# A change to a kernel

A Trainium2 kernel in raw Bass. Each change is traced through the code before it is run; then its result is given, and at the end why.

## The inputs

From the reference program:

~~~python
kernel_name = 'mk_xattn_seq_d4_seqx_r8_4c3444'
~~~

The reference program's inputs, by name, type and shape:

~~~text
x: float32 [8, 128, 256]
ctx_2048: float32 [8, 128, 256]
mask_BxS2_ik0: int32 [8, 128]
mask_BxS2_bf1: bool [8, 128]
mask_Bx1x2048_bf1: bool [8, 1, 256]
L0_xattn_Wqkv0: float32 [3072, 128]
L0_xattn_Wqkv1: float32 [3072, 128]
L0_xattn_Winj0: float32 [3072, 128]
L0_xattn_Winj1: float32 [3072, 128]
L0_xattn_Wo: float32 [128, 1024]
L0_xattn_bo: float32 [128]
L0_xattn_r_w_bias: float32 [16, 64]
L1_xattn_q_w: float32 [256, 256]
L1_xattn_q_b: float32 [256]
L1_xattn_kv_w: float32 [256, 512]
L1_xattn_kv_b: float32 [512]
L1_xattn_out_w: float32 [256, 256]
L1_xattn_out_b: float32 [256]
L1_xattn_postnorm_w: float32 [256]
L1_xattn_mlp_w1: float32 [256, 1024]
L1_xattn_mlp_b1: float32 [1024]
L1_xattn_mlp_w2: float32 [1024, 256]
L1_xattn_mlp_b2: float32 [256]
L2_xattn_ln1_w: float32 [256]
L2_xattn_ln1_b: float32 [256]
L2_xattn_q_w: float32 [256, 256]
L2_xattn_q_b: float32 [256]
L2_xattn_k_w: float32 [256, 256]
L2_xattn_k_b: float32 [256]
L2_xattn_v_w: float32 [256, 256]
L2_xattn_v_b: float32 [256]
L2_xattn_cproj_w: float32 [256, 256]
L2_xattn_cproj_b: float32 [256]
L2_xattn_ln2_w: float32 [256]
L2_xattn_ln2_b: float32 [256]
L2_xattn_fc_w: float32 [256, 1024]
L2_xattn_fc_b: float32 [1024]
L2_xattn_proj_w: float32 [1024, 256]
L2_xattn_proj_b: float32 [256]
L3_xattn_Wq: float32 [128, 128]
L3_xattn_bq: float32 [128]
L3_xattn_Wk: float32 [128, 128]
L3_xattn_bk: float32 [128]
L3_xattn_Wv: float32 [128, 128]
L3_xattn_bv: float32 [128]
~~~

## The kernel

This version passes the check below. Parts that the changes do not touch are left out, as marked.

~~~python
from contextlib import ExitStack
import concourse.bass as bass
from concourse import mybir
from concourse.alu_op_type import AluOpType as ALU
F32 = mybir.dt.float32
BF16 = mybir.dt.bfloat16
I32 = mybir.dt.int32
U8 = mybir.dt.uint8
ACT = mybir.ActivationFunctionType
AX_X = mybir.AxisListType.X
P = 128
B = 8
D = 256
NH = 16
HG = 4
NG = NH // HG
NQKV = 3 * NH * 64
NEG = -(2.0 ** 100)
GELU_C = 0.7978845608028654
# ... lines 20 to 31 stand in the diff
SC_BASE = {0: 0, 1: 16, 2: 24, 3: 28}
# ... lines 33 to 42 stand in the diff
BODY = ["wo", "kp0", "kp1", "kp2", "q1", "k1", "v1", "v1c", "qp0", "o1", "qp1", "oT", "vp0", "m0", "m1", "k2",
        "vp1", "w2", "qp2", "v2", "yT", "vp2", "q2", "kp3", "o2", "k3", "yT2", "v3", "n0", "n1", "vp3", "w4",
        "q3", "qp3"]
LAST = [u for u in BODY if u not in PROJ]
TAKEN = {"wo": ("x0", 1, 1),
         "q1": ("Qx", 12, 4), "k1": ("K1", 1, 1), "v1": ("V1", 2, 1), "v1c": ("V1", 2, 2), "o1": ("xa", 2, 1), "oT": ("oT", 3, 1),
         "m0": ("X", 4, 1), "m1": ("X", 4, 2), "k2": ("K2", 1, 1), "w2": ("x1", 1, 1), "yT": ("oT", 3, 2),
         "q2": ("Qx", 12, 8), "v2": ("V2", 1, 1), "o2": ("xa", 2, 2), "k3": ("K3", 1, 1),
         "yT2": ("oT", 3, 3), "n0": ("X", 4, 3), "n1": ("X", 4, 4), "v3": ("v3", 1, 1), "w4": ("x3", 1, 1),
         "q3": ("Qx", 12, 12)}
TAKEN.update({u: ({"q": "Q0", "k": "K0", "v": "V0"}[u[0]], 4, int(u[-1]) + 1) for u in PROJ})
def build(nc, z_in, ctxT_in, ctx_in, mask1, mask2, mask3, w0, wo, w1qk, w1v, w1o, w1a, w1b,
          w2qkv, w2o, w2a, w2b, w3, cols_in, rows_in, ident_in, hmask_in, sel_in, out):
    with ExitStack() as stack:
        def sb(name, shape, dt=F32):
            return stack.enter_context(nc.sbuf_tensor(name, shape, dt))
# ... lines 59 to 62 left out
        MX = [ps(f"MX{i}") for i in range(2)]
        SC = [ps(f"SC{i}") for i in range(2)]
        PV = [ps(f"PV{i}") for i in range(2)]
        GP = [ps(f"GP{i}") for i in range(2)]
        W0 = sb("W0", [P, 6, 4, 512])
        WO = sb("WO", [P, 8, P])
        W1QK = sb("W1QK", [P, 2, 2, D])
        W1V = sb("W1V", [P, 2, D])
        W1O = sb("W1O", [P, NG, D])
        W2QKV = sb("W2QKV", [P, 3, 2, D])
        W2O = sb("W2O", [P, NG, D])
        WA = sb("WA", [P, 2, 1024])
        WB = sb("WB", [P, 8, D])
        W3 = sb("W3", [P, 3, P])
        cols = sb("cols", [P, NCOLS])
        rows = sb("rows", [P, NROWS])
        ident = sb("ident", [P, P])
# ... lines 80 to 89 stand in the diff
        X, T, G = (work[:, 1024 * i:1024 * i + 1024] for i in range(3))
        zP = sb("zP", [P, D])
        uP = sb("uP", [P, D])
        zR = sb("zR", [P, D])
        uC = sb("uC", [P, D])
# ... lines 95 to 98 left out
        Qb = sb("Qb", [P, 2, HG, D], BF16)
# ... lines 100 to 102 left out
        mx = sb("mx", [P, 2, 2, HG])
        nm = sb("nm", [P, 2, 2, 8], BF16)
        nmT = sb("nmT", [P, 2, D], BF16)
        U3 = sb("U3", [P, NG, D])
        x0, lat, junk, rec = (U3[:, i, :] for i in range(4))
        K1 = sb("K1", [P, 2, D])
        K1b = sb("K1b", [P, 2, D], BF16)
        V1 = sb("V1", [P, 2, NH, 32])
        K2 = sb("K2", [P, 2, P])
        K2b = sb("K2b", [P, 2, P], BF16)
        V2 = sb("V2", [P, NH, 32])
        K3 = sb("K3", [P, D])
        K3b = sb("K3b", [P, D], BF16)
# ... lines 116 to 121 left out
        xa = sb("xa", [P, D])
        xb = sb("xb", [P, D])
        oT = sb("oT", [P, 2, P])
        x1 = sb("x1", [P, D])
        x3 = x1
        stat = sb("stat", [P, 16])
# ... lines 128 to 144 left out
        scratch = nc.dram_tensor("scratch", [P, NG, D], F32, kind="Internal").ap()
        def col(name, i=0):
            return cols[:, COLS[name][0] + i:COLS[name][0] + i + 1]
        def colrange(name, a, b):
            return cols[:, COLS[name][0] + a:COLS[name][0] + b]
        def row(name):
            return rows[:, ROWS[name][0]:ROWS[name][0] + ROWS[name][1]]
# ... lines 152 to 155 left out
        const_p, const_v = sem("const_p"), sem("const_v")
# ... lines 157 to 159 left out
        mx_done, s_hi, nm_ready, nmT_ready, p_ready, ps_ready = (
            sem(n) for n in ("mx_done", "s_hi", "nm_ready", "nmT_ready", "p_ready", "ps_ready"))
        (s_Q0, s_Qb, s_K0, s_V0, s_A0, s_x0, s_x0T, s_var0, s_pow0, s_latT, s_lat, s_hT, s_Qx, s_K1, s_K1b, s_V1, s_K2,
         s_K2b, s_V2, s_K3, s_K3b, s_v3, s_V3, s_Ax, s_U3) = (sem("s_" + n) for n in (
             "Q0", "Qb", "K0", "V0", "A0", "x0", "x0T", "var0", "pow0", "latT", "lat", "hT", "Qx", "K1", "K1b", "V1", "K2",
             "K2b", "V2", "K3", "K3b", "v3", "V3", "Ax", "U3"))
        (s_res1, s_res2, s_xa, s_ssq, s_var, s_pow, s_xb, s_oT, s_X, s_sq, s_T, s_th, s_G, s_x1, s_x3) = (
            sem("s_" + n) for n in ("res1", "res2", "xa", "ssq", "var", "pow", "xb", "oT", "X", "sq", "T", "th",
# ... lines 168 to 176 left out
        class Order:
            def __init__(self, names, base, b):
                self.names, self.base, self.b = names, base, b
            def at(self, name):
# ... lines 181 to 193 left out
        by_tile = {"x0": s_x0,  "Qx": s_Qx, "K1": s_K1, "V1": s_V1,
                   "xa": s_xa, "oT": s_oT, "X": s_X, "K2": s_K2, "x1": s_x1, "V2": s_V2, "K3": s_K3,
                   "v3": s_v3, "x3": s_x3, "Q0": s_Q0, "K0": s_K0, "V0": s_V0}
        def order_of(b):
            return Order(LAST if is_last(b) else BODY, b * (len(BODY) // 2) + len(PROJ) // 2, b)
        prologue = Order(PROJ, 0, None)
        def mx_bank_taken(b, n):
# ... lines 201 to 207 stand in the diff
            if m < 8:
                return s_A0, 8 * k + m + 1
            if m < PV_BASE[1]:
                return (s_hT, k + 1) if m == 8 else (s_lat, k + 1)
# ... lines 212 to 218 left out
        class Apart:
# ... lines 220 to 223 left out
            def wait(self, *waits):
# ... lines 225 to 227 left out
                self.eng.tensor_tensor(self.scratch, half[:], half[:], ALU.add).then_inc(self.s, 1)
# ... lines 229 to 231 left out
        class Chain:
# ... lines 233 to 236 left out
            def step(self, instruction, apart=None):
                instruction.then_inc(self.s, 1)
                self.n += 1
                if apart is not None:
                    apart.wait((self.s, self.b * self.per_batch + self.n))
                else:
# ... lines 243 to 248 stand in the diff
                return [h, h + 1], u % 2, D
            return list(range(HG * g, HG * g + HG)), u if L == 1 else 0, P
# ... lines 251 to 256 stand in the diff
            return before
        EARLY = {11: 2, 12: 2, 13: 1, 14: 1}
        def early_maxima(n):
            units = order_of_maxima(0)[-1]
            if n is None:
                return units
            at = sum(count for m, count in EARLY.items() if m < n)
            return units[at:at + EARLY.get(n, 0)]
# ... lines 265 to 272 left out
        def _(sp):
# ... lines 274 to 278 left out
            for i in range(6):
                sp.dma_start(W0[:, i], w0[i]).then_inc(ld_w0[i], 16)
                if i == 0:
# ... lines 282 to 284 left out
                    sp.dma_start(sel32, sel_in).then_inc(ld_par, 16)
            sp.dma_start(WO[:], wo).then_inc(ld_wo, 16)
            sp.dma_start(rows[:], rows_in.to_broadcast([P, NROWS])).then_inc(ld_rows, 16)
            for dst, src in ((W1QK, w1qk), (W1V, w1v), (W1O, w1o)):
                sp.dma_start(dst[:], src).then_inc(ld_w1, 16)
            load_mlp(w1a, w1b)
            for dst, src in ((W2QKV, w2qkv), (W2O, w2o)):
                sp.dma_start(dst[:], src).then_inc(ld_w2, 16)
# ... lines 293 to 296 left out
            def body(b):
# ... lines 298 to 318 left out
                sp.wait_ge(s_x1, b + 1)
# ... lines 320 to 326 left out
                for q in range(3):
                    for g in range(NG):
                        src = scratch.rearrange("(s r) g i -> g s r i", r=32)[g][:, 8 * q:8 * q + 8, :]
                        sp.dma_start(C3[32 * g:32 * g + 32, q, :], src).then_inc(ld_c3, 16)
# ... lines 331 to 334 left out
        def _(pe):
            def project(name, o, k):
# ... lines 337 to 342 left out
                if name[0] in "qk":
                    for c in range(2):
                        piece, at = divmod((2 * i + c + (8 if name[0] == "k" else 0)) * P, 512)
                        pe.wait_ge(ld_w0[piece], 16)
                        for s in range(2):
                            dst = GP[bank][:, c * D + s * P:c * D + s * P + P]
                            pe.matmul(dst, W0[:, piece, 2 * s, at:at + P], zP[:, s * P:s * P + P],
                                      start=True, stop=False)
                            mm = pe.matmul(dst, W0[:, piece, 2 * s + 1, at:at + P], uP[:, s * P:s * P + P],
                                           start=False, stop=True)
                else:
# ... lines 354 to 356 left out
                    mm = pe.matmul(GP[bank][:], uP[:, s * P:s * P + P], W0[:, 4 + w, 2 * s + 1, :],
                                   start=False, stop=True)
                mm.then_inc(gp_full[bank], 1)
            def maxima_pass(b, L, Kb, mrow, ready):
                steps = STEPS[L]
                halves = 2 if L in (0, 3) else 1
# ... lines 363 to 369 left out
                def maxima(g, u):
                    n = MX_UNITS.index((L, g, u))
                    dst = MX[n % 2]
                    wait(pe, *mx_bank_taken(b, n))
                    if mrow is not None:
                        keys = mrow.shape[1]
                        pe.matmul(dst[:].rearrange("p (a k) -> p a k", k=keys), sel[:, HG, :],
                                  mrow.unsqueeze(1).to_broadcast([P, 512 // keys, keys]), start=True, stop=False,
                                  skip_group_check=True)
                    if L in (0, 3):
                        parts = [(HG * g + u, s) for s in range(2)]
                    else:
                        per = HG // steps
                        parts = [(HG * g + per * u + j, 0) for j in range(per)]
                    w = 512 // len(parts)
                    for j, (h, s) in enumerate(parts):
                        mm = pe.matmul(dst[:, j * w:j * w + w], Qb[:, g % 2, h % HG, s * P:s * P + P], Kb(h),
                                       start=mrow is None, stop=True, skip_group_check=True)
                    mm.then_inc(mx_full[n % 2], 1)
                def shift_rows(g):
# ... lines 390 to 398 stand in the diff
                        shift_rows(g)
                    else:
                        if u == 0:
                            ready_group(g)
                        maxima(g, u)
                return make
            def attention(b, o, L, make, K, Qf, V, v_ready, between=None, beside=None, amid=None):
                steps = STEPS[L]
                def scores(g, u):
                    n = SC_BASE[L] + g * steps + u
# ... lines 409 to 419 stand in the diff
                def pv(g, u):
                    n = SC_BASE[L] + g * steps + u
                    heads, kc, w = unit_heads(L, g, u)
                    m = PV_BASE[L] + {0: 2 * g + u // 2, 3: g // 2}.get(L, g)
# ... lines 424 to 426 left out
                    at = w * (g % 2) if L == 3 else 0
                    for j, h in enumerate(heads):
                        if L == 0:
                            dst, v = PV[m % 2][64 * j:64 * j + 64, 0:D], V[:, kc, h * 64:h * 64 + 64]
                        else:
                            s = 32 * (h % HG)
                            dst, v = PV[m % 2][s:s + 32, at:at + w], V(h, kc)
                        mm = pe.matmul(dst, v, Pr[:, n % 4, j * w:j * w + w], start=(kc == 0),
                                       stop=(kc == 1 or L == 2), skip_group_check=True)
                    mm.then_inc(pv_done, 1)
                def denominator(c):
                    pe.wait_ge(ps_ready, 8 * b + c + 1)
                    for j in range(2):
                        mm = pe.matmul(PV[c % 2][64 * j:64 * j + 64, D:2 * D], ones[:],
                                       Psum[:, c % 2, j * D:j * D + D], start=True, stop=True,
                                       skip_group_check=True)
                    mm.then_inc(den_done, 1)
                def out_chunk(c):
# ... lines 445 to 449 left out
                    mm = pe.matmul(GP[bank][:, 0:D], WO[:, c, :], A0[:, c, :], start=(c == 0), stop=(c == 7),
                                   skip_group_check=True)
                    if c == 7:
                        mm.then_inc(gp_full[bank], 1)
# ... lines 454 to 483 left out
            def body(b):
# ... lines 485 to 495 left out
                def transpose_pair(name, src, ready):
                    g, full = begin(name, ready)
                    for c in range(2):
                        mm = pe.transpose(g[:, c * P:c * P + P], src[:, c * P:c * P + P], ident[:])
                    mm.then_inc(full, 1)
                def heads_T(name, W, rhs, width, *ready):
                    g, full = begin(name, *ready)
                    for m in range(2):
                        for c in range(2):
                            mm = pe.matmul(g[:, m * width:m * width + width], W[:, c, m * P:m * P + P], rhs(c),
                                           start=(c == 0), stop=(c == 1), skip_group_check=True)
                    mm.then_inc(full, 1)
                def slots_out(name, W, which):
                    g, full = begin(name)
                    for s in range(NG):
                        pe.wait_ge(s_Ax, 8 * b + 4 * which + s + 1)
                        mm = pe.matmul(g[:, 0:D], Ax[:, s, :], W[:, s, :], start=(s == 0), stop=(s == NG - 1))
                    mm.then_inc(full, 1)
                def mlp_in(name, *ready):
                    g, full = begin(name, *ready)
                    for j in range(4):
                        f = 4 * int(name[1]) + j
                        for c in range(2):
                            mm = pe.matmul(g[:, j * P:j * P + P], WA[:, c, f * P:f * P + P], oT[:, c, :],
                                           start=(c == 0), stop=(c == 1), skip_group_check=True)
                    mm.then_inc(full, 1)
                def mlp_out(name, which):
                    g, full = begin(name)
                    for f in range(8):
                        if f % 4 == 0:
                            pe.wait_ge(s_G, 4 * b + 2 * which + f // 4 + 1)
                        mm = pe.matmul(g[:, 0:D], G[:, f * P:f * P + P], WB[:, f, :], start=(f == 0), stop=(f == 7))
                    mm.then_inc(full, 1)
# ... lines 529 to 532 left out
                for c in range(2):
                    mm = pe.transpose(PV[0][:, c * P:c * P + P], x0[:, c * P:c * P + P], ident[:])
                mm.then_inc(s_x0T, 1)
# ... lines 536 to 538 left out
                def v1(name, kc):
                    g, full = begin(name)
                    for c in range(2):
                        mm = pe.matmul(g[:, 0:D], hT[:, c, kc * P:kc * P + P], W1V[:, c, :],
                                       start=(c == 0), stop=(c == 1))
                    mm.then_inc(full, 1)
                v1("v1", 1)
                def amid1():
                    wait(pe, *pv_bank_taken(b, 9))
                    for c in range(2):
                        mm = pe.transpose(PV[1][:, c * P:c * P + P], hT[:, c, P:D], ident[:])
                    mm.then_inc(s_latT, 1)
# ... lines 551 to 567 left out
                for c in range(2):
                    mm = pe.matmul(g[:, 0:D], hT[:, c, 0:P], W2QKV[:, 2, c, :], start=(c == 0), stop=(c == 1))
                mm.then_inc(full, 1)
# ... lines 571 to 582 left out
                for kc in range(2):
                    mm = pe.matmul(g[:, kc * P:kc * P + P], uC[:, kc * P:kc * P + P], W3[:, 2, :],
                                   start=True, stop=True, skip_group_check=True)
                mm.then_inc(full, 1)
# ... lines 587 to 600 left out
            pe.wait_ge(const_v, 1)
# ... lines 602 to 609 left out
        def _(act):
# ... lines 611 to 614 left out
            def project(name, o):
                g = take(o, name)
                i = int(name[-1])
                if name[0] == "k":
                    act.activation(K0[:, 2 * i:2 * i + 2, :].rearrange("p c l -> p (c l)"), g[:], ACT.Copy)\
                        .then_inc(s_K0, 1)
                else:
                    s, w = divmod(i, 2)
                    act.activation(V0[:, s, w * 512:w * 512 + 512], g[:], ACT.Copy).then_inc(s_V0, 1)
            def shift_rows(b, L, g):
# ... lines 625 to 631 stand in the diff
                k, j = (b - 1, j + 16) if j < 0 else (b, j)
                wait(act, mx_done, SC_N * k + SC_BASE[j // 4] + (j % 4 + 1) * STEPS[j // 4])
                dst = Qb[:, g % 2]
                if L == 0:
                    act.wait_ge(s_K0, 4 * b + g + 1)
                    act.activation(K0b[:, g % 2], K0[:, 2 * g:2 * g + 2, :], ACT.Copy)
                    act.wait_ge(s_Q0, 4 * b + g + 1)
                    src = Q0[:, HG * g:HG * g + HG, :]
                elif L == 3:
                    act.wait_ge(s_Qx, 12 * b + 9 + g)
                    src = Q3[:, HG * (g % 3):HG * (g % 3) + HG, :]
                else:
                    act.wait_ge(s_Qx, 12 * b + 4 * (L - 1) + g + 1)
                    dst, src = Qb[:, g % 2, :, 0:P], Q12[:, HG * g:HG * g + HG, :]
                act.activation(dst, src, ACT.Copy).then_inc(s_Qb, 1)
            def early(b):
                return [lambda: cast(b, 0, 0), lambda: cast(b, 0, 1), lambda: shift_rows(b, 0, 0)]
            def attention(b, L, scale, after=None, amid=None, filling=None):
                steps = STEPS[L]
                def exp(n):
                    kc = unit_heads(L, *divmod(n, steps))[1]
                    n += SC_BASE[L]
                    act.wait_ge(sc_full, SC_N * b + n + 1)
                    wait(act, pv_done, SC_N * b + n - 3)
                    if 4 <= n < 20:
                        act.wait_ge(ps_ready, 8 * b + (n - 4) // 2 + 1)
                    bias = {0: 0.0, 1: bcol[:, kc:kc + 1], 2: bcol[:, 2:3], 3: bcol[:, 3 + kc:4 + kc]}[L]
                    act.activation(Pr[:, n % 4, :], SC[n % 2][:], ACT.Exp, bias=bias, scale=scale)\
                        .then_inc(p_ready, 1)
                if L != 0:
                    cast(b, L, 0)
# ... lines 663 to 688 stand in the diff
                    act.activation(T[:, h], X[:, h], ACT.Square, scale=GELU_A ** 0.5).then_inc(s_sq, 1)
                between()
                for i in range(2):
# ... lines 692 to 712 stand in the diff
                if not is_first(b):
                    std3(b - 1)
                fill("kp0", "kp1", "kp2")
# ... lines 716 to 738 stand in the diff
                    wait(act, st_u3, 16 * b)
                    act.activation(U3[:, 2 * i:2 * i + 2, :].rearrange("p g i -> p (g i)"), PV[(PV_BASE[3] + i) % 2][:],
                                   ACT.Copy).then_inc(s_U3, 1)
                def after(n):
                    if n == 10:
                        sums(0)
                    if n in (8, 12, 14) and not is_last(b):
                        early(b + 1)[(8, 12, 14).index(n)]()
                attention(b, 3, 8.0 ** -0.5, after)
                sums(1)
                act.wait_ge(s_xm, b + 1)
                for i, (src, func) in enumerate(((xm, ACT.Copy), (xm, ACT.Square), (m3, ACT.Copy))):
                    act.activation(junk3, src[:], func, accum_out=stat[:, 4 + i:5 + i]).then_inc(s_nst, 1)
                    act.wait_ge(s_nst, 3 * b + i + 1)
            act.wait_ge(const_v, 1)
# ... lines 754 to 762 left out
        def _(dve):
            chain = Chain(dve, v_step, V_STEPS)
# ... lines 765 to 770 left out
            def project(name, o):
                g = take(o, name)
                i = int(name[-1])
                for r in range(2):
                    p = slice(64 * r, 64 * r + 64)
                    bias = colrange("rwb", 2 * i, 2 * i + 2)[p].unsqueeze(2).to_broadcast([64, 2, D])
                    ins = dve.tensor_tensor(Q0[p, 4 * i + r:4 * i + r + 3:2, :],
                                            g[p, :].rearrange("p (c l) -> p c l", c=2), bias, ALU.add)
                ins.then_inc(s_Q0, 1)
            def maxima(b, L, g, u):
                steps = STEPS[L]
                halves = 2 if L in (0, 3) else 1
                if u == "T":
                    return
                n = MX_UNITS.index((L, g, u))
# ... lines 786 to 801 stand in the diff
                    for g, u in order_of_maxima(L)[-1]:
                        if (g, u) == (0, "T"):
                            amid()
                        maxima(b, L, g, u)
                for n in range(NG * STEPS[L]):
                    for unit in order_of_maxima(L)[n]:
                        maxima(b, L, *unit)
                    if after_step:
                        after_step(n)
            def quotient0(b, c):
# ... lines 812 to 814 left out
                dve.tensor_tensor(A0[:, c, :], PV[c % 2][:, 0:D], rec, ALU.mult).then_inc(s_A0, 1)
            def quotient(b, L, g):
# ... lines 817 to 822 left out
                dve.tensor_tensor(Ax[:, g, :], bank, den, ALU.mult).then_inc(s_Ax, 1)
            def blocks12(o, name, bias):
                g = take(o, name)
                for i in range(NG):
                    dve.scalar_tensor_tensor(
# ... lines 828 to 831 left out
                        op0=ALU.add, op1=ALU.mult).then_inc(s_Qx, 1)
            def block3(b, o, i):
                g = take(o, "q3")
                at = HG * (i % 3)
                if i == 3:
                    dve.wait_ge(sc_full, SC_N * b + SC_BASE[3] + 4)
                dve.scalar_tensor_tensor(
                    out=Q3[:, at:at + HG, :], in0=g[:, 0:D].unsqueeze(1).to_broadcast([P, HG, D]),
                    scalar=col("bq"), in1=hmask[:, 8 + HG * i:8 + HG * i + HG].unsqueeze(2).to_broadcast([P, HG, D]),
                    op0=ALU.add, op1=ALU.mult).then_inc(s_Qx, 1)
            def mlp(b, o, names, bias, which):
                for i, name in enumerate(names):
                    g = take(o, name)
                    h = slice(512 * i, 512 * i + 512)
                    dve.tensor_tensor(X[:, h].rearrange("p (f k) -> p f k", k=P),
                                      g[:].rearrange("p (f k) -> p f k", k=P),
                                      colrange(bias, 4 * i, 4 * i + 4).unsqueeze(2).to_broadcast([P, 4, P]),
                                      ALU.add).then_inc(s_X, 1)
                for i in range(2):
                    h = slice(512 * i, 512 * i + 512)
                    dve.wait_ge(s_sq, 4 * b + 2 * which + i + 1)
                    dve.scalar_tensor_tensor(out=T[:, h], in0=T[:, h], scalar=1.0, in1=X[:, h], op0=ALU.add,
                                             op1=ALU.mult).then_inc(s_T, 1)
                for i in range(2):
                    h = slice(512 * i, 512 * i + 512)
# ... lines 857 to 872 stand in the diff
                ending.step(dve.reciprocal(C3[:, 2, :], C3[:, 2, :]))
                ending.step(dve.tensor_tensor(C3[:, 0, :], C3[:, 0, :], C3[:, 2, :], ALU.mult))
                ending.step(dve.tensor_tensor(C3[:, 1, :], C3[:, 1, :], C3[:, 2, :], ALU.mult))
                ending.step(dve.tensor_tensor(C3[:, 2, :], C3[:, 0, :], C3[:, 0, :], ALU.mult))
                ending.step(dve.tensor_tensor(C3[:, 1, :], C3[:, 1, :], C3[:, 2, :], ALU.subtract))
                dve.tensor_scalar(C3[:, 1, :], C3[:, 1, :], 0.0, None, ALU.max).then_inc(s_v, 1)
            def output3(b):
                dve.wait_ge(s_std, b + 1)
                dve.wait_ge(s_xn, b + 1)
                ending.step(dve.tensor_tensor(C3[:, 3, :], C3[:, 3, :], xn[:], ALU.mult))
                ending.step(dve.tensor_tensor(C3[:, 3, :], C3[:, 3, :], C3[:, 0, :], ALU.add))
                dve.tensor_tensor(C3[:, 3, :], C3[:, 3, :], m3[:], ALU.mult).then_inc(s_o3, 1)
                ending.end()
            def body(b):
# ... lines 887 to 900 left out
                def v1(name, kc):
                    g = take(o, name)
                    dve.tensor_tensor(V1[:, kc, :, 0:16], g[:, 0:D].rearrange("p (h d) -> p h d", d=16),
                                      row("vb1").rearrange("p (h d) -> p h d", d=16), ALU.add).then_inc(s_V1, 1)
# ... lines 905 to 909 left out
                dve.scalar_tensor_tensor(out=x0, in0=g[:, 0:D], scalar=col("bo"), in1=zR[:], op0=ALU.add,
                                         op1=ALU.add).then_inc(s_x0, 1)
                dve.wait_ge(s_x0T, b + 1)
                g = PV[0]
                for c in range(2):
                    ins = dve.bn_stats(stat0[:, 6 * c:6 * c + 6], g[:, c * P:c * P + P])
                chain.step(ins, apart)
                for c in range(2):
                    ins = dve.bn_aggr(stat0[:, 12 + 2 * c:14 + 2 * c], stat0[:, 6 * c:6 * c + 6])
                chain.step(ins)
                dve.tensor_scalar(stat0[:, 16:18], stat0[:, 13:16:2], 1e-5, None, ALU.add).then_inc(s_var0, 1)
                dve.wait_ge(s_pow0, b + 1)
                for c in range(2):
                    ins = dve.tensor_scalar(hT[:, c, P:D], g[:, c * P:c * P + P], stat0[:, 12 + 2 * c:13 + 2 * c],
                                            stat0[:, 18 + c:19 + c], ALU.subtract, ALU.mult)
                ins.then_inc(s_hT, 1)
# ... lines 926 to 932 left out
                attention(b, 1, steps1, lambda: (v1("v1c", 0), fill("qp0")))
# ... lines 934 to 936 left out
                dve.wait_ge(s_res1, 2 * b + 1)
                dve.tensor_tensor(xa[:], g[:, 0:D], res1[:], ALU.add).then_inc(s_xa, 1)
                dve.wait_ge(s_ssq, b + 1)
                dve.tensor_scalar(stat[:, 1:2], stat[:, 0:1], 1.0 / D, 1e-6, ALU.mult, ALU.add).then_inc(s_var, 1)
# ... lines 941 to 948 stand in the diff
                dve.scalar_tensor_tensor(out=x1[:], in0=g[:, 0:D], scalar=0.5, in1=res2[:], op0=ALU.mult,
                                         op1=ALU.add).then_inc(s_x1, 1)
                def meanwhile():
                    fill("qp2")
# ... lines 953 to 959 stand in the diff
                    quotient(b, 2, g)
# ... lines 961 to 967 stand in the diff
                                  .to_broadcast([P, 2, NH, 8]), ALU.add).then_inc(s_v3, 1)
                mlp(b, o, ("n0", "n1"), "fcb", 1)
                g = take(o, "w4")
                dve.wait_ge(s_res2, 2 * b + 2)
                dve.scalar_tensor_tensor(out=x3[:], in0=g[:, 0:D], scalar=0.5, in1=res2[:], op0=ALU.mult,
                                         op1=ALU.add).then_inc(s_x3, 1)
# ... lines 974 to 983 left out
                attention(b, 3, steps3, lambda: block3(b, o, 2))
                dve.wait_ge(s_nst, 3 * b + 3)
                dve.reciprocal(stat[:, 7:8], stat[:, 6:7]).then_inc(s_ninv, 1)
                chain.end()
                apart.end()
            dve.memset(Q0[:], 0.0)
            dve.memset(nmT[:], 0.0)
            dve.memset(V1[:], 1.0)
# ... lines 992 to 998 stand in the diff
            for unit in early_maxima(None):
                maxima(0, 0, *unit)
            dve.wait_ge(ld_rows, 16)
            every_batch(dve, body)
# ... lines 1003 to 1005 left out
        def _(pool):
            chain = Chain(pool, p_step, P_STEPS)
            apart = Apart(pool, gate[:, 0:1], p_apart, 4)
            def power(b, k):
                pool.wait_ge(s_var, 3 * b + k)
                pool.tensor_tensor(stat[:, 2:3], stat[:, 1:2], half[:], ALU.pow).then_inc(s_pow, 1)
            def body(b):
                chain.begin(b)
                apart.begin(b)
                for c in range(8):
                    if c == 4:
                        apart.wait((ld_msk, 112 * b + 112))
                        for dst, src, value in (
# ... lines 1019 to 1021 left out
                            pool.tensor_scalar(dst, src, 0.0, value, ALU.is_equal, ALU.mult).then_inc(s_msk, 1)
# ... lines 1023 to 1031 left out
                pool.tensor_tensor(res1[:], lat, row("ob1"), ALU.add).then_inc(s_res1, 1)
                pool.tensor_tensor(res2[:], lat, row("b2"), ALU.add).then_inc(s_res2, 1)
                apart.wait((s_o3, b))
                pool.tensor_scalar(m3[:], m3row[:], 0.0, None, ALU.add).then_inc(s_msk, 1)
                power(b, 1)
                power(b, 2)
                pool.wait_ge(s_x1, b + 1)
                pool.tensor_tensor(res1[:], x1[:], row("cb"), ALU.add).then_inc(s_res1, 1)
                power(b, 3)
                pool.tensor_tensor(res2[:], xa[:], row("pb"), ALU.add).then_inc(s_res2, 1)
                pool.wait_ge(s_x3, b + 1)
                pool.wait_ge(s_msk, N_MSK * (b + 1))
                pool.tensor_tensor(xm[:], x3[:], m3[:], ALU.mult).then_inc(s_xm, 1)
# ... lines 1045 to 1052 left out
                pool.tensor_tensor(xn[:], xn[:], m3[:], ALU.mult).then_inc(s_xn, 1)
                chain.end()
# ... lines 1055 to 1060 left out
            pool.memset(ones[:], 1.0).then_inc(const_p, 1)
            pool.wait_ge(const_p, 1)
            pool.wait_ge(ld_rows, 16)
            every_batch(pool, body)
def launch_constants(np):
# ... lines 1066 to 1075 stand in the diff
    import concourse.bacc as bacc
    from concourse.bass_utils import run_bass_kernel_spmd
    a = {k: np.asarray(v) for k, v in inputs.items()}
    l1 = {k[9:]: v for k, v in a.items() if k.startswith("L1_")}
    l2 = {k[9:]: v for k, v in a.items() if k.startswith("L2_")}
    def chunks(w):
        return w.reshape(-1, P, w.shape[1]).transpose(1, 0, 2)
    def columns(v):
        return v.reshape(-1, P).T
    def slots(w):
        out = np.zeros((NG, HG, 32, w.shape[1]), w.dtype)
        out[:, :, :16] = w.reshape(NG, HG, 16, -1)
        return out.reshape(NG, P, -1).transpose(1, 0, 2)
    w0 = np.stack([a["L0_xattn_" + n].T for n in ("Wqkv0", "Winj0", "Wqkv1", "Winj1")], axis=1)
    w0 = w0.reshape(P, 4, 6, 512).transpose(2, 0, 1, 3)
# ... lines 1091 to 1100 stand in the diff
        "ctx_in": a["ctx_2048"],
        "mask1": a["mask_BxS2_ik0"].reshape(B, 1, P),
        "mask2": a["mask_BxS2_bf1"].view(np.uint8).reshape(B, 1, P),
        "mask3": a["mask_Bx1x2048_bf1"].view(np.uint8).reshape(B, 1, D),
        "w0": w0, "wo": chunks(a["L0_xattn_Wo"].T),
        "w1qk": np.stack([chunks(l1["q_w"]), chunks(kv_w[:, :, 0])], axis=1),
        "w1v": chunks(kv_w[:, :, 1]), "w1o": slots(l1["out_w"]),
        "w1a": chunks(l1["mlp_w1"]), "w1b": chunks(l1["mlp_w2"]),
        "w2qkv": np.stack([chunks(l2[n]) for n in ("q_w", "k_w", "v_w")], axis=1),
        "w2o": slots(l2["cproj_w"]), "w2a": chunks(l2["fc_w"]), "w2b": chunks(l2["proj_w"]),
        "w3": np.stack([a["L3_xattn_" + n].T for n in ("Wq", "Wk", "Wv")], axis=1),
        "cols_in": np.concatenate([columns(parts[n]) for n in COLS], axis=1),
# ... lines 1113 to 1123 left out
~~~

## The check

Each version is built for the chip and then run in the instruction-level simulator with its race detector on. The run must end, and the outputs must be finite and agree with the reference within bounds. A version can fail by a data race, a semaphore race, a deadlock, NaN or inf, wrong values, a read of memory that it has not written, or a refusal by the build. The simulator fills memory that was never written with NaN and refuses most reads of bytes that still belong to an earlier tile.

## Change 1, to the kernel above

~~~diff
--- before.py
+++ after.py
@@ -20,12 +20,12 @@
 GELU_A = 0.044715
 COLS = {}
 for _name, _n in (("bo", 1), ("rwb", 8), ("qb1", 2), ("kb1", 2), ("b1", 8), ("qb2", 2), ("kb2", 2),
-                  ("fcb", 8), ("bq", 1), ("bk", 1)):
+                  ("fcb", 8), ("bq", 1), ("bk", 1), ("pw", 2), ("ln1w", 2), ("ln1b", 2), ("ln2w", 2), ("ln2b", 2)):
     COLS[_name] = (sum(n for _, n in COLS.values()), _n)
 NCOLS = sum(n for _, n in COLS.values())
 ROWS = {}
-for _name, _n in (("vb1", D), ("ob1", D), ("pw", D), ("b2", D), ("ln1w", D), ("ln1b", D), ("vb2", D),
-                  ("cb", D), ("ln2w", D), ("ln2b", D), ("pb", D), ("bv", P)):
+for _name, _n in (("vb1", D), ("ob1", D), ("b2", D), ("vb2", D),
+                  ("cb", D), ("pb", D), ("bv", P)):
     ROWS[_name] = (sum(n for _, n in ROWS.values()), _n)
 NROWS = sum(n for _, n in ROWS.values())
 STEPS = {0: 4, 1: 2, 2: 1, 3: 4}
@@ -33,10 +33,14 @@
 SC_N = 44
 PV_BASE = {0: 0, 1: 10, 2: 14, 3: 18}
 PV_N = 20
-MX_UNITS = [(L, g, u) for L in range(4) for g in range(NG) for u in [*range(STEPS[L]), "T"]]
+MX_UNITS = [(L, g, u) for L in (0, 1) for g in range(NG) for u in [*range(STEPS[L]), "T"]]
+MX_UNITS += [(2, 0, 0), (2, 1, 0), (2, 0, "T"), (2, 2, 0), (2, 3, 0), (2, 2, "T")]
+MX_UNITS += [(3, g, u) for g in range(NG) for u in [*range(STEPS[3]), "T"]]
 MX_N = len(MX_UNITS)
+SHIFTS = [(L, g) for L, g, u in MX_UNITS if u == "T"]
+SHIFT_N = len(SHIFTS)
 N_MSK = 7
-V_STEPS = 8 + 2 + 8 * 2 + 8
+V_STEPS = 8 + 2 + 8 * 2 + 4
 P_STEPS = 7
 F_STEPS = 7
 PROJ = [f"qp{i}" for i in range(4)] + [f"kp{i}" for i in range(4)] + [f"vp{i}" for i in range(4)]
@@ -80,10 +84,11 @@
         identb = sb("identb", [P, P], BF16)
         hmask = sb("hmask", [P, 8 + 16])
         sel = sb("sel", [P, HG + 1, P], BF16)
+        sel2 = sb("sel2", [P, 8, P], BF16)
         ones = sb("ones", [P, 64])
         stat0 = sb("stat0", [P, 20])
         work = sb("work", [P, 3 * HG * D])
-        sel32 = work[:, 0:(HG + 1) * P].rearrange("p (h k) -> p h k", k=P)
+        sel32 = work[:, 0:(HG + 9) * P].rearrange("p (h k) -> p h k", k=P)
         A0 = work[:, 0:8 * D].rearrange("p (c l) -> p c l", l=D)
         Q12 = work[:, 0:NH * P].rearrange("p (h l) -> p h l", l=P)
         Q3 = work[:].rearrange("p (h l) -> p h l", l=D)
@@ -201,7 +206,7 @@
             L, g, u = MX_UNITS[n - 2]
             k = b - 1 if n < 2 else b
             if u == "T":
-                return nmT_ready, 16 * k + 4 * L + g + 1
+                return nmT_ready, SHIFT_N * k + SHIFTS.index((L, g)) + 1
             return mx_done, SC_N * k + SC_BASE[L] + g * STEPS[L] + u + 1
         def pv_bank_taken(b, m):
             k, m = (b - 1, m + PV_N - 2) if m < 2 else (b, m - 2)
@@ -243,6 +248,8 @@
                     self.eng.wait_ge(self.s, self.b * self.per_batch + self.n)
             def end(self):
                 assert self.n == self.per_batch, self.n
+        def shifts(b, L, g):
+            return SHIFT_N * b + SHIFTS.index((L, g // 2 * 2 if L == 2 else g)) + 1
         def unit_heads(L, g, u):
             if L in (0, 3):
                 h = HG * g + 2 * (u // 2)
@@ -251,6 +258,9 @@
         def order_of_maxima(L):
             steps = STEPS[L]
             before = [[] for _ in range(NG * steps + 1)]
+            if L == 2:
+                before[-1], before[0], before[1] = [(0, 0), (1, 0), (0, "T"), (2, 0)], [(3, 0)], [(2, "T")]
+                return before
             for _, g, u in (unit for unit in MX_UNITS if unit[0] == L):
                 at = g * steps - 1 if u == "T" else g * steps + u - steps - 1
                 before[max(at, -1)].append((g, u))
@@ -390,9 +400,12 @@
                     n = MX_UNITS.index((L, g, "T"))
                     rows_out = MX[n % 2][:].bitcast(BF16)
                     wait(pe, *mx_bank_taken(b, n))
-                    pe.wait_ge(nm_ready, 16 * b + 4 * L + g + 1)
-                    for s in range(halves):
-                        mm = pe.transpose(rows_out[0:8, s * P:s * P + P], nm[:, g % 2, s, :], identb[:])
+                    pe.wait_ge(nm_ready, shifts(b, L, g))
+                    if L == 2:
+                        mm = pe.transpose(rows_out[0:16, 0:P], nm[:, g // 2].rearrange("p s k -> p (s k)"), identb[:])
+                    else:
+                        for s in range(halves):
+                            mm = pe.transpose(rows_out[0:8, s * P:s * P + P], nm[:, g % 2, s, :], identb[:])
                     mm.then_inc(mx_full[n % 2], 1)
                 def make(g, u):
                     if u == "T":
@@ -409,11 +422,11 @@
                     heads, kc, w = unit_heads(L, g, u)
                     wait(pe, p_ready, SC_N * b + n - 1)
                     if u == 0:
-                        pe.wait_ge(nmT_ready, 16 * b + 4 * L + g + 1)
+                        pe.wait_ge(nmT_ready, shifts(b, L, g))
                     for j, h in enumerate(heads):
                         dst = SC[n % 2][:, j * w:j * w + w]
-                        pe.matmul(dst, sel[:, h % HG, :], nmT[:, g % 2, 0:w], start=True, stop=False,
-                                  skip_group_check=True)
+                        which, shift = (sel2[:, h % 8, :], g // 2) if L == 2 else (sel[:, h % HG, :], g % 2)
+                        pe.matmul(dst, which, nmT[:, shift, 0:w], start=True, stop=False, skip_group_check=True)
                         mm = pe.matmul(dst, K(h)[:, kc * P:kc * P + P], Qf(h), start=False, stop=True,
                                        skip_group_check=True)
                     mm.then_inc(sc_full, 1)
@@ -625,7 +638,8 @@
                 n = MX_UNITS.index((L, g, "T"))
                 w = D if L in (0, 3) else P
                 act.wait_ge(mx_full[n % 2], b * (MX_N // 2) + n // 2 + 1)
-                act.activation(nmT[0:8, g % 2, 0:w], MX[n % 2][:].bitcast(BF16)[0:8, 0:w], ACT.Copy)\
+                rows, ring = (16, g // 2) if L == 2 else (8, g % 2)
+                act.activation(nmT[0:rows, ring, 0:w], MX[n % 2][:].bitcast(BF16)[0:rows, 0:w], ACT.Copy)\
                     .then_inc(nmT_ready, 1)
             def cast(b, L, g):
                 j = 4 * L + g - 2
@@ -663,26 +677,27 @@
                     if amid:
                         amid()
                     cast(b, L, 1)
+                    if L == 2:
+                        cast(b, L, 2)
+                        cast(b, L, 3)
                     shift_rows(b, L, 0)
                     if filling:
                         filling()
-                lead = steps + 2 if steps == 1 else steps + 3
-                if steps < lead - steps:
-                    cast(b, L, 2)
                 for n in range(NG * steps):
                     for g, u in order_of_maxima(L)[n]:
                         if u == "T":
                             shift_rows(b, L, g)
                     exp(n)
-                    if (n + lead) % steps == 0 and 2 <= (n + lead) // steps < NG:
-                        cast(b, L, (n + lead) // steps)
+                    g, u = divmod(n + steps + 3, steps)
+                    if L != 2 and u == 0 and 2 <= g < NG:
+                        cast(b, L, g)
                     if after:
                         after(n)
             def std3(b):
                 act.wait_ge(s_v, b + 1)
                 wait(act, st_out, 16 * b)
                 act.activation(C3[:, 3, :], C3[:, 1, :], ACT.Sqrt).then_inc(s_std, 1)
-            def mlp(b, which, between):
+            def mlp(b, which, between, after=lambda: None):
                 for i in range(2):
                     h = slice(512 * i, 512 * i + 512)
                     act.wait_ge(s_X, 4 * b + 2 * which + i + 1)
@@ -692,21 +707,26 @@
                     h = slice(512 * i, 512 * i + 512)
                     act.wait_ge(s_T, 4 * b + 2 * which + i + 1)
                     act.activation(T[:, h], T[:, h], ACT.Tanh, scale=GELU_C).then_inc(s_th, 1)
+                after()
             def body(b):
                 o = order_of(b)
                 def fill(*names):
                     if not is_last(b):
                         for name in names:
                             project(name, o)
-                def turned(name, dst, s):
+                def turned(name, weight, bias=None):
                     g = take(o, name)
-                    act.activation(dst, g[:, 0:D].rearrange("p (c k) -> p c k", c=2), ACT.Copy).then_inc(s, 1)
-                def keys(name, K, Kb, bias, width, s, sb):
+                    for c in range(2):
+                        ins = act.activation(oT[:, c, :], g[:, c * P:c * P + P], ACT.Identity, scale=col(weight, c),
+                                             bias=col(bias, c) if bias else 0.0)
+                    ins.then_inc(s_oT, 1)
+                def keys(name, K, bias, width, s):
                     g = take(o, name)
                     for m in range(len(bias)):
                         ins = act.activation(K[:, m, :], g[:, m * width:m * width + width], ACT.Identity,
                                              bias=bias[m])
                     ins.then_inc(s, 1)
+                def keys_bf16(K, Kb, s, sb):
                     act.wait_ge(s, b + 1)
                     act.activation(Kb, K, ACT.Copy).then_inc(sb, 1)
                 attention(b, 0, 0.125)
@@ -716,23 +736,26 @@
                 def latents():
                     act.wait_ge(s_latT, b + 1)
                     act.activation(lat, PV[1][:, 0:D], ACT.Copy).then_inc(s_lat, 1)
-                attention(b, 1, 1.0 / 16, amid=lambda: keys("k1", K1[:], K1b[:], [col("kb1", 0), col("kb1", 1)], D,
-                                                            s_K1, s_K1b), filling=latents)
+                def keys1():
+                    keys("k1", K1[:], [col("kb1", 0), col("kb1", 1)], D, s_K1)
+                    keys_bf16(K1[:], K1b[:], s_K1, s_K1b)
+                attention(b, 1, 1.0 / 16, amid=keys1, filling=latents)
                 act.wait_ge(s_xa, 2 * b + 1)
                 act.activation(junk, xa[:], ACT.Square, accum_out=stat[:, 0:1]).then_inc(s_ssq, 1)
-                turned("oT", oT[:], s_oT)
+                turned("oT", "pw")
                 fill("vp0")
-                mlp(b, 0, lambda: keys("k2", K2[:], K2b[:], [col("kb2", 0), col("kb2", 1)], P, s_K2, s_K2b))
+                mlp(b, 0, lambda: keys("k2", K2[:], [col("kb2", 0), col("kb2", 1)], P, s_K2),
+                    lambda: keys_bf16(K2[:], K2b[:], s_K2, s_K2b))
                 fill("vp1")
-                turned("yT", oT[:], s_oT)
+                turned("yT", "ln1w", "ln1b")
                 fill("vp2")
                 attention(b, 2, 0.25, filling=lambda: fill("kp3"))
-                keys("k3", K3[:].unsqueeze(1), K3b[:].unsqueeze(1), [col("bk")], D, s_K3, s_K3b)
-                turned("yT2", oT[:], s_oT)
+                keys("k3", K3[:].unsqueeze(1), [col("bk")], D, s_K3)
+                turned("yT2", "ln2w", "ln2b")
                 def squares():
                     act.wait_ge(s_v3, b + 1)
                     act.activation(V3[:, :, :, 8:16], V3[:, :, :, 0:8], ACT.Square).then_inc(s_V3, 1)
-                mlp(b, 1, squares)
+                mlp(b, 1, lambda: None, lambda: (squares(), keys_bf16(K3[:], K3b[:], s_K3, s_K3b)))
                 fill("vp3")
                 def sums(i):
                     act.wait_ge(pv_done, SC_N * b + SC_BASE[3] + 8 * i + 8)
@@ -786,16 +809,22 @@
                 dve.wait_ge(mx_full[n % 2], b * (MX_N // 2) + n // 2 + 1)
                 if halves == 2:
                     dst, a = mx[:, g % 2, :, u], 2
+                elif L == 2:
+                    dst, a = mx[:, g // 2, g % 2, :], HG
                 else:
                     a = HG // steps
                     dst = mx[:, g % 2, 0, a * u:a * u + a]
                 dve.tensor_reduce(dst, MX[n % 2][:].rearrange("p (a k) -> p a k", a=a), AX_X, ALU.max,
                                   negate=True).then_inc(mx_done, 1)
-                if u == steps - 1:
-                    m, hi, lo = mx[:, g % 2, 0:halves], nm[:, g % 2, 0:halves, 0:4], nm[:, g % 2, 0:halves, 4:8]
+                if u == steps - 1 and (L != 2 or g % 2):
+                    if L == 2:
+                        m, at = (t[:, g // 2].rearrange("p s k -> p (s k)") for t in (mx, nm))
+                        hi, lo = at[:, 0:8], at[:, 8:16]
+                    else:
+                        m, hi, lo = mx[:, g % 2, 0:halves], nm[:, g % 2, 0:halves, 0:4], nm[:, g % 2, 0:halves, 4:8]
                     dve.wait_ge(mx_done, SC_N * b + SC_BASE[L] + (g + 1) * steps)
                     dve.tensor_copy(hi, m).then_inc(s_hi, 1)
-                    dve.wait_ge(s_hi, 16 * b + 4 * L + g + 1)
+                    dve.wait_ge(s_hi, shifts(b, L, g))
                     dve.tensor_tensor(lo, m, hi, ALU.subtract).then_inc(nm_ready, 1)
             def attention(b, L, after_step=None, amid=lambda: None):
                 if L != 0:
@@ -857,16 +886,15 @@
                     dve.wait_ge(s_th, 4 * b + 2 * which + i + 1)
                     dve.scalar_tensor_tensor(out=G[:, h], in0=T[:, h], scalar=1.0, in1=X[:, h], op0=ALU.add,
                                              op1=ALU.mult).then_inc(s_G, 1)
-            def layer_norm(b, src, ready, w, bias, k, meanwhile=lambda: None):
+            def layer_norm(b, src, ready, k, meanwhile=lambda: None):
                 dve.wait_ge(*ready)
                 chain.step(dve.bn_stats(stat[:, 8:14], src[:]), apart)
                 chain.step(dve.bn_aggr(stat[:, 14:16], stat[:, 8:14]))
                 dve.tensor_scalar(stat[:, 1:2], stat[:, 15:16], 1e-5, None, ALU.add).then_inc(s_var, 1)
                 meanwhile()
                 dve.wait_ge(s_pow, 3 * b + k)
-                chain.step(dve.tensor_scalar(xb[:], src[:], stat[:, 14:15], stat[:, 2:3], ALU.subtract, ALU.mult))
-                chain.step(dve.tensor_tensor(xb[:], xb[:], row(w), ALU.mult))
-                dve.tensor_tensor(xb[:], xb[:], row(bias), ALU.add).then_inc(s_xb, 1)
+                dve.tensor_scalar(xb[:], src[:], stat[:, 14:15], stat[:, 2:3], ALU.subtract, ALU.mult)\
+                    .then_inc(s_xb, 1)
             def end3(b):
                 ending.begin(b)
                 dve.wait_ge(ld_c3, 16 * 3 * NG * (b + 1))
@@ -941,8 +969,7 @@
                 fill("qp1")
                 dve.wait_ge(s_pow, 3 * b + 1)
                 dve.wait_ge(s_xa, 2 * b + 1)
-                dve.scalar_tensor_tensor(out=xb[:], in0=xa[:], scalar=stat[:, 2:3], in1=row("pw"), op0=ALU.mult,
-                                         op1=ALU.mult).then_inc(s_xb, 1)
+                dve.tensor_scalar(xb[:], xa[:], stat[:, 2:3], None, ALU.mult).then_inc(s_xb, 1)
                 mlp(b, o, ("m0", "m1"), "b1", 0)
                 g = take(o, "w2")
                 dve.wait_ge(s_res2, 2 * b + 1)
@@ -953,7 +980,7 @@
                     g = take(o, "v2")
                     dve.tensor_tensor(V2[:, :, 0:16], g[:, 0:D].rearrange("p (h d) -> p h d", d=16),
                                       row("vb2").rearrange("p (h d) -> p h d", d=16), ALU.add).then_inc(s_V2, 1)
-                layer_norm(b, x1, (s_x1, b + 1), "ln1w", "ln1b", 2, meanwhile)
+                layer_norm(b, x1, (s_x1, b + 1), 2, meanwhile)
                 blocks12(o, "q2", "qb2")
                 attention(b, 2, lambda n: quotient(b, 2, n - 3) if n == 3 else None)
                 for g in (1, 2, 3):
@@ -961,7 +988,7 @@
                 g = take(o, "o2")
                 dve.wait_ge(s_res1, 2 * b + 2)
                 dve.tensor_tensor(xa[:], g[:, 0:D], res1[:], ALU.add).then_inc(s_xa, 1)
-                layer_norm(b, xa, (s_xa, 2 * b + 2), "ln2w", "ln2b", 3)
+                layer_norm(b, xa, (s_xa, 2 * b + 2), 3)
                 g = take(o, "v3")
                 dve.tensor_tensor(V3[:, :, :, 0:8], g[:, 0:D].rearrange("p (c h d) -> p c h d", c=2, d=8),
                                   row("bv").rearrange("p (h d) -> p h d", d=8).unsqueeze(1)
@@ -992,7 +1019,8 @@
             dve.memset(V2[:], 1.0)
             dve.wait_ge(ld_par, 64)
             dve.tensor_copy(identb[:], ident[:])
-            dve.tensor_copy(sel[:], sel32).then_inc(const_v, 1)
+            dve.tensor_copy(sel[:], sel32[:, 0:HG + 1, :])
+            dve.tensor_copy(sel2[:], sel32[:, HG + 1:, :]).then_inc(const_v, 1)
             dve.wait_ge(const_v, 1)
             for name in PROJ[:4]:
                 project(name, prologue)
@@ -1066,10 +1094,12 @@
     ident = np.eye(P, dtype=np.float32)
     p = np.arange(P)
     hmask = np.concatenate([p[:, None] // 16 == np.arange(8)[None], p[:, None] // 8 == np.arange(16)[None]], axis=1)
-    sel = np.zeros((P, HG + 1, P), np.float32)
+    sel = np.zeros((P, HG + 9, P), np.float32)
     for h in range(HG):
         sel[h, h] = sel[HG + h, h] = 1.0
     sel[0, HG] = 1.0
+    for h in range(8):
+        sel[h, HG + 1 + h] = sel[8 + h, HG + 1 + h] = 1.0
     return ident, hmask.astype(np.float32), sel
 def kernel(**inputs):
     import numpy as np
@@ -1091,10 +1121,11 @@
     kv_w, kv_b = l1["kv_w"].reshape(D, D, 2), l1["kv_b"].reshape(D, 2)
     parts = {"bo": a["L0_xattn_bo"], "rwb": a["L0_xattn_r_w_bias"].reshape(-1), "qb1": l1["q_b"],
              "kb1": kv_b[:, 0], "b1": l1["mlp_b1"], "qb2": l2["q_b"], "kb2": l2["k_b"], "fcb": l2["fc_b"],
-             "bq": a["L3_xattn_bq"], "bk": a["L3_xattn_bk"]}
-    rows = {"vb1": kv_b[:, 1], "ob1": l1["out_b"], "pw": l1["postnorm_w"], "b2": l1["mlp_b2"],
-            "ln1w": l2["ln1_w"], "ln1b": l2["ln1_b"], "vb2": l2["v_b"], "cb": l2["cproj_b"],
-            "ln2w": l2["ln2_w"], "ln2b": l2["ln2_b"], "pb": l2["proj_b"], "bv": a["L3_xattn_bv"]}
+             "bq": a["L3_xattn_bq"], "bk": a["L3_xattn_bk"], "pw": l1["postnorm_w"], "ln1w": l2["ln1_w"],
+             "ln1b": l2["ln1_b"], "ln2w": l2["ln2_w"], "ln2b": l2["ln2_b"]}
+    rows = {"vb1": kv_b[:, 1], "ob1": l1["out_b"], "b2": l1["mlp_b2"],
+            "vb2": l2["v_b"], "cb": l2["cproj_b"],
+            "pb": l2["proj_b"], "bv": a["L3_xattn_bv"]}
     ident, hmask, sel = launch_constants(np)
     arrays = {
         "z_in": a["x"], "ctxT_in": a["ctx_2048"].transpose(0, 2, 1).reshape(B, 2, P, P).transpose(0, 2, 1, 3),
~~~

### Trace

1. The hunks in order.
 - COLS gains five two-column entries. ROWS loses five rows.
 - MX_UNITS for L=2 becomes six units instead of eight. SHIFTS and SHIFT_N are new. V_STEPS drops by 4.
 - `sel2` is added, and `sel32` grows to 13 slices of `work`.
 - `mx_bank_taken`, `shifts` and `order_of_maxima(2)` use the new counts.
 - PE `shift_rows` and scores use 16 rows and `sel2` for L=2.
 - ACT `shift_rows` writes `nmT[0:16]`, and the ACT attention's cast placement is rewritten.
 - ACT mlp gains `after`. `turned` applies scale and bias. `keys` is split into `keys` and `keys_bf16`.
 - DVE maxima pairs the groups of L=2. `layer_norm` and the first xb lose their row products.
 - The host arrays follow.

2. MX_UNITS lengths: L0 has 20, L1 has 12, L2 has 6 and L3 has 20, so MX_N = 58 and MX_N // 2 = 29. Each bank gets 29 fills per batch, and L2 holds indices 32 to 37. Index 34 (T0) waits on unit 32 through mx_done 24+1. Index 36 waits on T0 through nmT_ready. Index 38 waits on (2,3,0) through mx_done 28. SHIFTS gives 4+4+2+4 = 14, and index 1 of the next batch waits 14k+14. The counts agree.

3. Do s_hi and nm_ready match `shifts`? DVE increments each once when `u == steps - 1 and (L != 2 or g % 2)`. For L=2 that is at g=1 and g=3, and `shifts(b, 2, 1)` = 14b+9 while g=3 gives 14b+10. L3 g=0 gives 14b+11. They match.

4. Is the layout right for L=2? mx[:, g//2] flattened has column 4*(g%2)+h. hi fills nm columns 0:8 and lo fills 8:16. The transpose gives rows 0 to 15. The host sets `sel[h, HG+1+h] = sel[8+h, HG+1+h]`, and scores use `sel2[:, h % 8]` with ring g//2. The right rows are added. Rows 8:16 left over in nmT meet zeros of `sel` in other layers and stay finite, and `dve.memset(nmT[:], 0.0)` covers the rest.

5. Could `nmT` ring 1 be overwritten while read? shift_rows(2,2) comes at n=1, and its former readers are the scores of L1 g=3, whose sc_full every exp of L1 has awaited. L3's first shifts follow the L2 exps. No overlap arises there.

6. `turned`: the transpose puts feature c*P+p on partition p, and `columns(v)` puts the weight at the same place in column c, so scale and bias are per-partition operands. The Trainium skill's ScalarE page ("ScalarE: Activation LUTs") allows such pointers. The increment sits on the second of two ACT instructions, and that queue is strict FIFO.

7. `layer_norm` now has 2 chain steps instead of 4, twice per batch, so 4 fewer. V_STEPS falls from +8 to +4. The final tensor_scalar reads stat[:, 14:15] after a chain wait, and stat[:, 2:3] after s_pow. This is consistent.

8. `keys_bf16` for K2 now runs after the tanh pair, still before ACT's L=2 attention. K3b and `squares` run before `fill("vp3")` and the L=3 attention. PE's mlp needs neither, as its printed matmuls read WA and oT, then G and WB. The bank of k3 is released by s_K3, which still comes early.

9. `sel32` takes 13*128 = 1664 of 3072 columns of `work`. `sel2` is copied ahead of the const_v increment, and the copy of `sel` ahead of it is on the same queue. Early work on `work` outside the printed lines cannot be seen.

10. The casts are next. Each batch must issue 16, since `cast` counts groups as 4L+g. How did the old code place them? `lead = steps + 2 if steps == 1 else steps + 3`.
 - L=1 has steps 2 and lead 5. The test `steps < lead - steps` is 2 < 3, true, so cast(b,1,2) came before the loop. Then n=1 gives 6 // 2 = 3, cast 3.
 - L=3 has lead 7 and 4 < 3 is false. n=1 gives 8 // 4 = 2 and n=5 gives 3.

11. The new code has `g, u = divmod(n + steps + 3, steps)` with `u == 0 and 2 <= g < NG`.
 - L=0 and L=3: n=1 gives (2,0) and n=5 gives (3,0), both cast.
 - L=2: the four casts stand before the shift.
 - L=1: n=0 gives divmod(5,2) = (2,1), nothing. n=1 gives (3,0), cast 3. n=2 gives (3,1). n=3 gives (4,0), outside NG. n=7 gives (6,0).
 Group 2 would need n = -1. The block before the loop, guarded by `if L == 2`, does not supply it. Does another line? `early` lists only L=0 casts, and `cast(b, L, 0)` and `cast(b, L, 1)` are the only others. So cast(b,1,2) is never issued.

12. Follow it in batch 0. After L0, s_Qb is 4. L1's casts 0 and 1 bring it to 6. ACT then performs shift_rows(0), the latents and exp(0), exp(1), and at n=1 cast 3 after mx_done reaches group 1's value. That could bring s_Qb to 7. The next cast on ACT is cast(0,2,0), placed after all eight exps of L1.

13. PE calls `ready_group(g)` at u=0 of each group. Its body is left out; s_Qb is the only signal the printed cast gives. With count 4L+g+1, group 2 waits for 7 and group 3 for 8. If group 2 is let through by cast 3's increment, it reads Qb[0] with group 0's queries. Group 3 then waits for 8, at order position 3*2+0-3 = 3.

14. Can ACT reach the L2 cast? exp(6) needs scores of group 3, which wait `nmT_ready` for shift (1,3). That needs the PE transpose, DVE's nm of group 3 and the PE maxima of group 3, which is stuck at s_Qb 8. ACT waits on PE and PE on ACT. If PE needs 7 before scores(1), it stalls even sooner. DVE waits on mx_full for the same unit. The cycle closes on every schedule, in the first batch.

15. Weighing: the paired shift of L=2, the column weights and the counts hold together, while the rewritten cast schedule drops group 2 of layer 1. The stale queries would change only maxima, and the run would stop before any output is compared. The forecast is a hang in layer 1 of batch 0, with the left-out body of `ready_group` as the remaining uncertainty.

Verdict before the run: it deadlocks (chance of passing: 3 in 100).

### Result

The version deadlocked.

~~~text
DeadlockException: Deadlock detected!
simulate(): machine quiescent with 18 timeline(s) still parked — deadlock:
  core 0 I-3616: parked on SemWait { wait: SyncWait { sync_type: semaphore, id: 126, ant_name: Some("sc_full"), wait_mode: sem_ge_imm, wait_value: Some(18), wait_reg: None }, receive_overhead_ns: 4 }
  core 0 I-4793: parked on SemWait { wait: SyncWait { sync_type: semaphore, id: 122, ant_name: Some("mx_full0"), wait_mode: sem_ge_imm, wait_value: Some(14), wait_reg: None }, receive_overhead_ns: 7 }
  core 0 I-6199: parked on SemWait { wait: SyncWait { sync_type: semaphore, id: 164, ant_name: Some("s_var"), wait_mode: sem_ge_imm, wait_value: Some(1), wait_reg: None }, receive_overhead_ns: 35 }
[cut]
~~~

## Trying a fix

Step 11 found it. ACT is parked on `sc_full` 18, which is `exp(1)` of L=1. DVE's `mx_full0` 14 is `MX_UNITS` index 26, unit (1, 2, 0). Both await the missing `cast(b, 1, 2)`. The message is cut. The repair restores that cast at its old place.

~~~diff
--- before.py
+++ after.py
@@ -684,4 +684,6 @@
                     if filling:
                         filling()
+                    if L == 1:
+                        cast(b, L, 2)
                 for n in range(NG * steps):
                     for g, u in order_of_maxima(L)[n]:
~~~

The cast waits for `mx_done` 44b + 18, the two maxima of group 0, which need neither a score nor this cast. `s_Qb` again rises 16 times a batch, and group 2 reads its own queries before `exp(0)`. L=0, L=2 and L=3 already have four casts each. The remaining risk is a fault the stop hid, in the paired shift of L=2 or the later `keys_bf16`. The counts agree there, so a pass is likely. Chance of passing: 88 in 100.

The patched version passed the check.

The run confirms that the restored `cast(b, 1, 2)` ends the deadlock and that the outputs agree; the patched version was not run on a chip. The patch cures the fault: group 2 of layer 1 gets its own queries. The try's words "group 2 reads its own queries before `exp(0)`" claim too much: the patch issues the cast ahead of `exp(0)` on ACT, while PE's read for unit (1,2,0) is due before scores(1) and no printed wait puts it before `exp(0)`. It gives up no part of the change. By the code, the cast could also stand ahead of `filling()`, since it waits only for group 0's maxima and for `s_Qx` 12b + 3.

## Why change 1 failed

The deciding rule comes from the code: each awaited increment must be issued, and on the engine that issues it, it must stand ahead of any wait that depends on it. Before the change, `if steps < lead - steps:` (2 < 3) placed the cast ahead of the loop and protected layer 1. `order_of_maxima(1)` puts unit (1,2,0) at 4 + 0 - 3 = 1, among the work due before scores(1). PE is likely held in `ready_group(2)`, whose body is left out. On a chip the same cycle of waits would hang; not run.

The trace in hindsight. Step 11 decided it: `cast(b, 1, 2)` would need n = -1. Step 12 is false where it says "ACT then performs shift_rows(0), the latents and exp(0), exp(1), and at n=1 cast 3". ACT parks in exp(1), so cast 3 is not reached and `s_Qb` stays at 6. Steps 13 and 14 build a later stall on `s_Qb` 8 and exp(6); step 14's alternative, "it stalls even sooner", is the one that happened. Step 14 is false where it calls the maxima of group 3 "stuck at s_Qb 8" and says that DVE waits "for the same unit": DVE is parked on unit (1, 2, 0), of group 2. Step 13 rested on the left-out body of `ready_group`; the result fits a count of 7 for group 2 without printing it. The other parts of the change, such as the paired shifts of layer 2, are supported by the patched version passing with them, though no run tested them alone.

To carry over. When a prefetch schedule driven by a lead and a modulus is rewritten, list for each layer which (layer, group) casts the loop and the code before it issue, and compare that list with the old one and with the consumer's position in the order.
